# A change to a kernel

A Trainium2 kernel in Tile. Each change is traced through the code before it is run; then its result is given, and at the end why.

## The inputs

From the reference program:

~~~python
kernel_name = 'mk_seq_preln_d1_jaxref_r4_85541d'
_drawn_inputs = setup_inputs
def setup_inputs(seed: int=0):
    np.random.seed(seed)
    _w = jnp.asarray
    def _L0_attn_setup():
        import jax, jax.numpy as jnp
        import numpy as np
        B, T, D, H = (64, 128, 256, 256)
        key = jax.random.key(seed)
        k1, k2, k3 = jax.random.split(key, 3)
        scale = 0.02
        return {'x': jax.random.normal(k1, (B, T, D), dtype=jnp.float32), 'Wi': jax.random.normal(k2, (H, D), dtype=jnp.float32) * scale, 'bi': jnp.zeros((H,), dtype=jnp.float32), 'Wh': jax.random.normal(k3, (H, H), dtype=jnp.float32) * scale, 'bh': jnp.zeros((H,), dtype=jnp.float32)}
    _L0_attn_in = _L0_attn_setup()
    def _L0_ffn_setup():
        import jax, jax.numpy as jnp
        import numpy as np
        B, T, D = (4, 512, 256)
        H, DH, E, SEL = (8, 64, 5, 2)
        def _topk_mask(logits, k):
            _, idx = jax.lax.top_k(logits, k)
            return jnp.sum(jax.nn.one_hot(idx, logits.shape[-1], dtype=logits.dtype), axis=-2)
        key = jax.random.key(seed)
        ks = jax.random.split(key, 7)
        s = 0.02
        x = jax.random.normal(ks[0], (B, T, D), dtype=jnp.float32)
        Wq = jax.random.normal(ks[1], (D, H * DH), dtype=jnp.float32) * s
        Wk = jax.random.normal(ks[2], (D, H * DH), dtype=jnp.float32) * s
        Ws = jax.random.normal(ks[3], (D, H * E), dtype=jnp.float32) * s
        Wd = jax.random.normal(ks[4], (D, H * E), dtype=jnp.float32) * s
        Wv = jax.random.normal(ks[5], (E, D, DH), dtype=jnp.float32) * s
        Wo = jax.random.normal(ks[6], (E, DH, D), dtype=jnp.float32) * s
        return {'x': x, 'Wq': Wq, 'Wk': Wk, 'Ws': Ws, 'Wd': Wd, 'Wv': Wv, 'Wo': Wo}
    _L0_ffn_in = _L0_ffn_setup()
    _d = {'L0_attn_x': _L0_attn_in['x'], 'L0_attn_Wi': _L0_attn_in['Wi'], 'L0_attn_bi': _L0_attn_in['bi'], 'L0_attn_Wh': _L0_attn_in['Wh'], 'L0_attn_bh': _L0_attn_in['bh'], 'L0_ffn_Wq': _L0_ffn_in['Wq'], 'L0_ffn_Wk': _L0_ffn_in['Wk'], 'L0_ffn_Ws': _L0_ffn_in['Ws'], 'L0_ffn_Wd': _L0_ffn_in['Wd'], 'L0_ffn_Wv': _L0_ffn_in['Wv'], 'L0_ffn_Wo': _L0_ffn_in['Wo']}
    _x0 = _d['L0_attn_x']
    _d['L0_attn_x'] = jax.random.normal(jax.random.fold_in(jax.random.key(seed), 1), (2, 2048, 256), dtype=_x0.dtype)
    del _x0
    return _d
def setup_inputs(seed=0):
    import zlib
    import numpy as np
    out = dict(_drawn_inputs(seed))
    spreads = {'L0_attn_bi': (0.0, 0.1), 'L0_attn_bh': (0.0, 0.1)}
    factors = {'L0_ffn_Wq': 8.0,
     'L0_ffn_Wk': 8.0,
     'L0_ffn_Ws': 7.448,
     'L0_ffn_Wd': 5.795,
     'L0_ffn_Wv': 2.752,
     'L0_ffn_Wo': 2.773}
    for name, (base, spread) in spreads.items():
        noise = np.random.default_rng([zlib.crc32(name.encode()), seed]).standard_normal(out[name].shape)
        drawn = base * np.exp(spread * noise) if base else spread * noise
        out[name] = jnp.asarray(drawn.astype(out[name].dtype))
    for name, factor in factors.items():
        out[name] = (out[name] * factor).astype(out[name].dtype)
    return out
~~~

## The kernel

This version passes the check below.

~~~python
from contextlib import ExitStack
import concourse.bass as bass
import concourse.tile as tile
from concourse import mybir
from concourse.masks import make_identity
from concourse._compat import with_exitstack
F32 = mybir.dt.float32
I32 = mybir.dt.int32
AF = mybir.ActivationFunctionType
ALU = mybir.AluOpType
AX = mybir.AxisListType
P = 128
EPS = 1e-5
PSUM = bass.MemoryType.PSUM
@with_exitstack
def rnn_then_switchhead_kernel(
    ctx: ExitStack,
    tc: tile.TileContext,
    x: bass.AP,
    WiT: bass.AP,
    bi: bass.AP,
    WhT: bass.AP,
    bh: bass.AP,
    Wq: bass.AP,
    Wk: bass.AP,
    Ws: bass.AP,
    Wd: bass.AP,
    Wv: bass.AP,
    Wo: bass.AP,
    out: bass.AP,
):
    nc = tc.nc
    B, T, D = x.shape
    E, _, DH = Wv.shape
    H = Wq.shape[1] // DH
    KC = D // P
    NCH = T // P
    NP = H // 2
    QB = 512
    NQ = T // QB
    QS = QB // P
    ED = E * DH
    HE = H * E
    SCALE = float(DH) ** -0.5
    const = ctx.enter_context(tc.tile_pool(name="const", bufs=1))
    keep = ctx.enter_context(tc.tile_pool(name="keep", bufs=1))
    early = ctx.enter_context(tc.tile_pool(name="early", bufs=1))
    rw = ctx.enter_context(ExitStack())
    rconst = rw.enter_context(tc.tile_pool(name="rconst", bufs=1))
    xt = []
    for c in range(NCH):
        t = rconst.tile([P, B, D], F32, tag=f"x{c}", name=f"x{c}")
        xt.append(t)
    dram = ctx.enter_context(tc.tile_pool(name="dram", bufs=1, space=bass.MemoryType.DRAM))
    x1d = dram.tile([NCH, P, B, D], F32, name="x1d")
    yd = dram.tile([B, T // 512, P, 4, E, DH], F32, name="yd")
    xvd = dram.tile([B, NCH // 4, P, 4, DH, E], F32, name="xvd")
    def load_x(c):
        nc.sync.dma_start(
            out=xt[c], in_=x.rearrange("b (n s) d -> s n b d", s=NCH)[c]
        )
    load_x(0)
    wi = rconst.tile([P, KC, D], F32, name="wi")
    wh = rconst.tile([P, KC, D], F32, name="wh")
    bias = rconst.tile([P, 2, KC], F32, name="bias")
    bsum = rconst.tile([P, KC], F32, name="bsum")
    nc.scalar.dma_start(out=wi, in_=WiT.rearrange("(c p) h -> p c h", p=P))
    nc.scalar.dma_start(out=wh, in_=WhT.rearrange("(c p) h -> p c h", p=P))
    with nc.allow_non_contiguous_dma(reason="two columns of biases"):
        nc.scalar.dma_start(out=bias[:, 0, :], in_=bi.rearrange("(c p) -> p c", p=P))
        nc.scalar.dma_start(out=bias[:, 1, :], in_=bh.rearrange("(c p) -> p c", p=P))
    ident = const.tile([P, P], F32, name="ident")
    make_identity(nc, ident)
    for c in range(1, NCH):
        load_x(c)
    wsd = const.tile([P, KC, 2 * HE], F32, name="wsd")
    nc.scalar.dma_start(out=wsd[:, :, 0:HE], in_=Ws.rearrange("(c p) g -> p c g", p=P))
    nc.scalar.dma_start(out=wsd[:, :, HE:], in_=Wd.rearrange("(c p) g -> p c g", p=P))
    wq = const.tile([P, KC, H * DH], F32, name="wq")
    wk = const.tile([P, KC, H * DH], F32, name="wk")
    wv = const.tile([P, KC, E, DH], F32, name="wv")
    wo = const.tile([P, (ED + P - 1) // P, D], F32, name="wo")
    nc.sync.dma_start(out=wq, in_=Wq.rearrange("(c p) h -> p c h", p=P))
    nc.sync.dma_start(out=wk, in_=Wk.rearrange("(c p) h -> p c h", p=P))
    for kc in range(KC):
        nc.sync.dma_start(
            out=wv[:, kc], in_=Wv[:, kc * P : (kc + 1) * P, :].rearrange("e p k -> p e k")
        )
    wo_rows = Wo.rearrange("e k d -> (e k) d")
    o_chunks = [(i, min(P, ED - i)) for i in range(0, ED, P)]
    nc.vector.memset(wo[:, len(o_chunks) - 1, :], 0.0)
    for i, (r0, n) in enumerate(o_chunks):
        nc.sync.dma_start(out=wo[0:n, i, :], in_=wo_rows[r0 : r0 + n, :])
    ones32 = const.tile([P, 32], F32, name="ones32")
    nc.vector.memset(ones32, 1.0)
    ramp = const.tile([P, E], F32, name="ramp")
    for e in range(E):
        nc.vector.memset(ramp[:, e : e + 1], float(e))
    xn2T = keep.tile([P, KC, B, T], F32, name="xn2T")
    gates_all = keep.tile([P, NCH, B, 2 * HE], F32, name="gates_all")
    ps_m = ctx.enter_context(tc.tile_pool(name="ps_m", bufs=2, space=PSUM))
    def misc(shape, nm):
        return ps_m.tile(shape, F32, tag="m", name=nm)
    heads = [(b, h) for b in range(B) for h in range(H)]
    HC = NCH // 2
    k_of, q_of = {}, {}
    def keys(i, part):
        b, h = heads[i]
        if part == 0:
            k_of[i] = early.tile([P, HC, P], F32, tag="k", bufs=2, name=f"k{i}")
        pk = misc([P, HC // 2, P], f"pk{i}_{part}")
        c0 = part * HC
        xc = xn2T[:, :, b, :].rearrange("p k (c o n) -> p k c o n", o=2, n=P)
        for kc in range(KC):
            for o in range(2):
                for g in range(0, DH, 32):
                    at_col = o * DH + g
                    nc.tensor.matmul(
                        pk[at_col : at_col + 32],
                        lhsT=wk[:, kc, h * DH + g : h * DH + g + 32],
                        rhs=xc[:, kc, c0 // 2 : (c0 + HC) // 2, o, :],
                        start=kc == 0,
                        stop=kc == KC - 1,
                        tile_position=(0, at_col),
                    )
        nc.scalar.copy(k_of[i][:, c0 // 2 : (c0 + HC) // 2, :], pk)
    def queries(i, part):
        b, h = heads[i]
        pq = misc([P, QB], f"pq{i}_{part}")
        for kc in range(KC):
            for o in range(2):
                n = 2 * part + o
                for g in range(0, DH, 32):
                    at_col = o * DH + g
                    nc.tensor.matmul(
                        pq[at_col : at_col + 32, :],
                        lhsT=wq[:, kc, h * DH + g : h * DH + g + 32],
                        rhs=xn2T[:, kc, b, n * QB : (n + 1) * QB],
                        start=kc == 0,
                        stop=kc == KC - 1,
                        tile_position=(0, at_col),
                    )
        q = early.tile([P, QB], F32, tag="q", bufs=2, name=f"q{i}_{part}")
        qs = early.tile([P, QB], F32, tag="qs", bufs=2, name=f"qs{i}_{part}")
        nc.scalar.mul(q, pq, SCALE)
        nc.sync.dma_start(out=qs[0:DH, :], in_=q[DH:P, :])
        nc.sync.dma_start(out=qs[DH:P, :], in_=q[0:DH, :])
        q_of[i, 2 * part] = (q, qs)
        q_of[i, 2 * part + 1] = (qs, q)
    def stats(pool, mv, src, nm):
        st = pool.tile([P, 6], F32, tag="ln_st", name=f"st{nm}")
        nc.vector.bn_stats(st, src)
        nc.vector.bn_aggr(mv, st)
    def guess(pool, mv, n, nm):
        neg = pool.tile([P, n], F32, tag=f"ln_m{n}", name=f"m{nm}")
        nc.vector.tensor_scalar(neg, mv[:, :, 0], -1.0, None, ALU.mult)
        v = pool.tile([P, n], F32, tag=f"ln_v{n}", name=f"v{nm}")
        nc.vector.tensor_scalar(v, mv[:, :, 1], EPS, None, ALU.add)
        half = pool.tile([P, n], I32, tag=f"ln_i{n}", name=f"i{nm}")
        nc.vector.tensor_scalar(half, v.bitcast(I32), 1, None, ALU.logical_shift_right)
        y = pool.tile([P, n], I32, tag=f"ln_y{n}", name=f"y{nm}")
        nc.vector.tensor_scalar(y, half, -1.0, float(0x5F3759DF), ALU.mult, ALU.add)
        return neg, v, y.bitcast(F32)
    def newton(pool, v, y, n, steps, nm):
        for k in steps:
            a = pool.tile([P, n], F32, tag=f"ln_a{n}", name=f"a{nm}_{k}")
            nc.vector.scalar_tensor_tensor(a, y, -0.5, y, ALU.mult, ALU.mult)
            h = pool.tile([P, n], F32, tag=f"ln_h{n}", name=f"h{nm}_{k}")
            nc.vector.tensor_tensor(h, a, v, ALU.mult)
            z = pool.tile([P, n], F32, tag=f"ln_z{n}", name=f"z{nm}_{k}")
            nc.vector.scalar_tensor_tensor(z, h, 1.5, y, ALU.add, ALU.mult)
            y = z
        return y
    def scales(pool, mv, n, nm):
        neg, v, y = guess(pool, mv, n, nm)
        return neg, newton(pool, v, y, n, range(3), nm)
    def normalize(dst, src, neg, y, k, eng=nc.gpsimd):
        eng.tensor_scalar(
            dst, src, neg[:, k : k + 1], y[:, k : k + 1], ALU.add, ALU.mult
        )
    def choose(pool, b, c0, n, half, nm, logits):
        gl = gates_all[:, c0 : c0 + n, b, half * HE : (half + 1) * HE]
        g = gl.rearrange("p c (h e) -> p c h e", e=E)
        nc.scalar.copy(logits, gl)
        g0 = logits.rearrange("p c (h e) -> p c h e", e=E)
        rank = pool.tile([P, n, H, E], F32, tag="rank", bufs=1, name=f"rank{nm}")
        nc.gpsimd.tensor_copy(
            rank.rearrange("p c h e -> p (c h) e"),
            ramp.unsqueeze(1).to_broadcast([P, n * H, E]),
        )
        if not half:
            sg = pool.tile([P, n, HE], F32, tag="sg", bufs=2, name=f"sg{nm}")
            nc.scalar.activation(sg, gl, AF.Tanh, scale=0.5)
        later = []
        for d in range(1, E):
            a = pool.tile([P, n, H, E - d], F32, tag=f"later{d}", bufs=1 + (d > 1), name=f"lt{nm}_{d}")
            nc.vector.tensor_tensor(a, g0[:, :, :, d:E], g[:, :, :, 0 : E - d], ALU.is_gt)
            later.append(a)
        def count(d):
            lo, hi = rank[:, :, :, 0 : E - d], rank[:, :, :, d:E]
            nc.gpsimd.tensor_tensor(lo, lo, later[d - 1], ALU.add)
            nc.gpsimd.tensor_tensor(hi, hi, later[d - 1], ALU.subtract)
        def take():
            rank_ = rank.rearrange("p c h e -> p c (h e)")
            if half:
                nc.gpsimd.tensor_scalar(gl, rank_, 1.5, None, ALU.is_lt)
                return
            nc.gpsimd.tensor_scalar(sg, sg, 0.5, 0.5, ALU.mult, ALU.add)
            nc.gpsimd.tensor_scalar(rank_, rank_, 1.5, None, ALU.is_lt)
            nc.gpsimd.tensor_tensor(gl, rank_, sg, ALU.mult)
        return [lambda d=d: count(d) for d in range(1, E)] + [take]
    S = NCH
    NS = P
    NEWTON = 3
    rst = rw.enter_context(tc.tile_pool(name="rst", bufs=1))
    xi = rst.tile([P, KC, S, B, NS], F32, name="xi")
    hs = rst.tile([P, KC, S, B, NS], F32, name="hs")
    ends = rst.tile([P, KC, B, NS + 1], F32, name="ends")
    ones = rst.tile([P, 1], F32, name="ones")
    nc.gpsimd.memset(ends, 0.0)
    nc.gpsimd.memset(ones, 1.0)
    with tc.tile_pool(name="prep", bufs=3) as pp, tc.tile_pool(
        name="lna", bufs=3
    ) as lnp, tc.tile_pool(name="ps_xi", bufs=3, space=PSUM) as ps_xi, tc.tile_pool(
        name="ps_t", bufs=3, space=PSUM
    ) as ps_t, tc.manual_schedule():
        norm_of, turned = {}, {}
        def measure(c0, n):
            mv = pp.tile([P, n * B, 2], F32, tag=f"mv{n}", name=f"mva{c0}")
            for c in range(c0, c0 + n):
                for b in range(B):
                    stats(lnp, mv[:, (c - c0) * B + b, :], xt[c][:, b, :], f"a{c}_{b}")
            neg, y = scales(lnp, mv, n * B, f"a{c0}")
            for c in range(c0, c0 + n):
                norm_of[c] = neg, y, (c - c0) * B
        def turn_in(c):
            neg, y, k = norm_of.pop(c)
            xn = pp.tile([P, B, D], F32, tag="xn", bufs=2, name=f"xn{c}")
            tp = ps_t.tile([P, KC, B, P], F32, tag="tp", name=f"tpa{c}")
            for b in range(B):
                normalize(xn[:, b, :], xt[c][:, b, :], neg, y, k + b)
                for kc in range(KC):
                    nc.tensor.transpose(tp[:, kc, b, :], xn[:, b, kc * P : (kc + 1) * P], ident)
            turned[c] = pp.tile([P, KC, B, P], F32, tag="xnT", bufs=2, name=f"xnT{c}")
            nc.scalar.copy(turned[c], tp)
        def project_in(c):
            xnT = turned.pop(c)
            for mc in range(KC):
                px = ps_xi.tile([P, B, P], F32, tag="px", name=f"px{c}_{mc}")
                for kc in range(KC):
                    nc.tensor.matmul(
                        px.rearrange("p b n -> p (b n)"),
                        lhsT=wi[:, kc, mc * P : (mc + 1) * P],
                        rhs=xnT[:, kc].rearrange("p b n -> p (b n)"),
                        start=kc == 0,
                        stop=kc == KC - 1,
                    )
                nc.scalar.activation(xi[:, mc, c], px, AF.Identity, bias=bsum[:, mc : mc + 1])
        groups, c0 = [], 0
        for n in (1, 1, 2, 3, 4, 5):
            groups.append((c0, n))
            c0 += n
        assert c0 == NCH
        measure(*groups.pop(0))
        nc.vector.tensor_tensor(bsum, bias[:, 0, :], bias[:, 1, :], ALU.add)
        for c in range(NCH):
            while groups and groups[0][0] <= c + 2:
                measure(*groups.pop(0))
            if c == 0:
                turn_in(0)
                project_in(0)
            if c + 1 < NCH:
                turn_in(c + 1)
            if c:
                project_in(c)
    TOL = 4 * 2.0**-23
    GC = NCH // 2
    SKIP = 3
    EARLY = S - 1
    sp = rw.enter_context(tc.tile_pool(name="step", bufs=3))
    lnp = rw.enter_context(tc.tile_pool(name="ln", bufs=2))
    ps_t = ctx.enter_context(ExitStack())
    pst = ps_t.enter_context(tc.tile_pool(name="ps_tb", bufs=2, space=PSUM))
    mv2 = [sp.tile([P, GC, 2], F32, tag=f"mv{g}", bufs=1, name=f"mvb{g}") for g in range(2)]
    tp_of, root_of = {}, {}
    def step(nm, s, prev, h, ps_h):
        for b in range(B):
            if prev is None:
                for mc in range(KC):
                    nc.scalar.activation(h[:, mc, b, :], xi[:, mc, s, b, :], AF.Tanh)
                continue
            pre = sp.tile([P, KC, NS], F32, tag=f"pre{b}", name=f"pre{nm}_{s}_{b}")
            for mc in range(KC):
                ph = ps_h.tile([P, NS], F32, tag=f"ph{b}_{mc}", name=f"ph{nm}_{s}_{b}_{mc}")
                for kc in range(KC):
                    nc.tensor.matmul(
                        ph,
                        lhsT=wh[:, kc, mc * P : (mc + 1) * P],
                        rhs=prev(kc, b),
                        start=kc == 0,
                        stop=kc == KC - 1,
                    )
                nc.vector.tensor_tensor(pre[:, mc, :], ph, xi[:, mc, s, b, :], ALU.add)
                nc.scalar.activation(h[:, mc, b, :], pre[:, mc, :], AF.Tanh)
    def run(nm, from_zero, keep_states, ps_h, beside=None):
        prev = None if from_zero else (lambda kc, b: ends[:, kc, b, 0:NS])
        for s in range(SKIP if from_zero else 0, S):
            if keep_states:
                h = hs[:, :, s]
            elif s == S - 1:
                h = ends[:, :, :, 1:]
            else:
                h = sp.tile([P, KC, B, NS], F32, tag="h", name=f"h{nm}_{s}")
            step(nm, s, prev, h, ps_h)
            if beside:
                beside(s)
            prev = lambda kc, b, h=h: h[:, kc, b, :]
    def turn_back(c, nm, eng=None):
        tp = pst.tile([P, B, KC, P], F32, tag="tp", name=f"tpb{nm}{c}")
        for b in range(B):
            for kc in range(KC):
                nc.tensor.transpose(tp[:, b, kc, :], hs[:, kc, c, b, :], ident)
        tp = tp.rearrange("p b c d -> p b (c d)")
        if eng is nc.vector:
            nc.vector.tensor_tensor(xt[c], xt[c], tp, ALU.add)
        else:
            hv = sp.tile([P, B, D], F32, tag="hv", bufs=2, name=f"hv{nm}{c}")
            nc.scalar.copy(hv, tp)
            nc.gpsimd.tensor_tensor(xt[c], xt[c], hv, ALU.add)
        nc.sync.dma_start(out=x1d[c], in_=xt[c])
    def stats_back(c, nm):
        stats(lnp, mv2[c // GC][:, c % GC, :], xt[c][:, 0, :], f"b{nm}{c}")
    def roots(mv, n, nm, pool=lnp, split=False):
        ps = misc([P, 4, n], f"rt{nm}")
        m, v, z = ps[:, 0], ps[:, 1], (ps[:, 2], ps[:, 3])
        r = pool.tile([P, 6, n], F32, tag=f"root{n}", bufs=2 if pool is lnp else 1, name=f"root{nm}")
        half, a, i = r[:, 3], r[:, 4], r[:, 5].bitcast(I32)
        nc.vector.tensor_scalar(m, mv[:, :, 0], -1.0, None, ALU.mult)
        nc.vector.tensor_scalar(v, mv[:, :, 1], EPS, None, ALU.add)
        nc.vector.tensor_scalar(half, v, -0.5, None, ALU.mult)
        nc.vector.tensor_scalar(i, v.bitcast(I32), 1, None, ALU.logical_shift_right)
        y = z[0]
        nc.vector.tensor_scalar(y.bitcast(I32), i, -1.0, float(0x5F3759DF), ALU.mult, ALU.add)
        nc.vector.tensor_copy(r[:, 0], m)
        yield
        for k in range(NEWTON):
            if y is None:
                z = misc([P, 2, n], f"ru{nm}")
                y = z[:, 0]
                nc.vector.tensor_copy(y, r[:, 1])
                z = y, z[:, 1]
            nc.vector.tensor_tensor(a, half, y, ALU.mult)
            nc.vector.tensor_tensor(a, a, y, ALU.mult)
            o = z[1] if y is z[0] else z[0]
            nc.vector.scalar_tensor_tensor(o, a, 1.5, y, ALU.add, ALU.mult)
            y = o
            if split and k == 0:
                nc.vector.tensor_copy(r[:, 1], y)
                y = None
            yield
        nc.vector.tensor_copy(r[:, 1], y)
        nc.vector.tensor_tensor(r[:, 2], r[:, 0], y, ALU.mult)
        yield r[:, 0], r[:, 1], r[:, 2]
    def norm_back(c, nm, eng):
        neg, y, off = root_of[c // GC]
        xn = sp.tile([P, 2, D], F32, tag="xn2", bufs=GC // 2, name=f"xn2{nm}_{c}")
        for o in range(2):
            x1, k = xt[c + o][:, 0, :], c % GC + o
            if eng[o] is nc.scalar:
                nc.scalar.activation(
                    xn[:, o, :], x1, AF.Identity, bias=off[:, k : k + 1], scale=y[:, k : k + 1]
                )
            else:
                normalize(xn[:, o, :], x1, neg, y, k, eng[o])
        return xn
    def turn_norm(c, xn, nm):
        tp = pst.tile([P, KC, 2, P], F32, tag="tp", name=f"tpc{nm}{c}")
        for o in range(2):
            for kc in range(KC):
                nc.tensor.transpose(tp[:, kc, o, :], xn[:, o, kc * P : (kc + 1) * P], ident)
        nc.scalar.copy(
            xn2T[:, :, 0, c * P : (c + 2) * P], tp.rearrange("p k o n -> p k (o n)")
        )
    pool2 = (nc.gpsimd, nc.gpsimd)
    xn_of = {}
    def beside(s):
        if s >= 1:
            turn_back(s - 1, "b")
        if s >= 2:
            stats_back(s - 2, "b")
        if s == GC + 2:
            root_of["todo"] = roots(mv2[0], GC, "b")
            next(root_of["todo"])
            next(root_of["todo"])
        if s == GC + 3:
            next(root_of["todo"])
            next(root_of["todo"])
        if s == GC + 4:
            *_, root_of[0] = root_of["todo"]
        if s >= GC + 4:
            c = 2 * (s - GC - 4)
            xn_of[c] = norm_back(c, "b", (nc.scalar, nc.gpsimd))
    def logits(c0, nm, between=None):
        pg = misc([P, 4, 2 * HE], f"pg{nm}{c0}")
        for c in range(c0, c0 + 4):
            for kc in range(KC):
                nc.tensor.matmul(
                    pg[:, c - c0, :],
                    lhsT=xn2T[:, kc, 0, c * P : (c + 1) * P],
                    rhs=wsd[:, kc, :],
                    start=kc == 0,
                    stop=kc == KC - 1,
                )
            if between and c == c0 + 1:
                between()
        nc.scalar.copy(gates_all[:, c0 : c0 + 4, 0, :], pg)
    with tc.tile_pool(name="ps_h", bufs=1, space=PSUM) as ps_h:
        with tc.manual_schedule():
            run("a", True, False, ps_h)
            run("b", False, True, ps_h, beside)
            N = KC * B * NS
            off = sp.tile([P, KC, B, NS], F32, tag="off", bufs=1, name="off")
            nc.vector.tensor_tensor(off, hs[:, :, S - 1], ends[:, :, :, 1:], ALU.subtract)
            good = sp.tile([P, KC, B, NS], F32, tag="good", bufs=1, name="good")
            nc.vector.tensor_scalar(good, off, TOL, None, ALU.is_le)
            nc.vector.scalar_tensor_tensor(good, off, -TOL, good, ALU.is_ge, ALU.mult)
            count = sp.tile([P, 1], F32, tag="count", bufs=1, name="count")
            nc.vector.tensor_reduce(count, good.rearrange("p c b n -> p (c b n)"), AX.X, ALU.add)
            turn_norm(0, xn_of.pop(0), "b")
            turn_back(S - 1, "b", nc.vector)
            for c in range(2, GC, 2):
                turn_norm(c, xn_of.pop(c), "b")
            pc = misc([1, 1], "pc")
            logits(
                0, "b",
                lambda: nc.tensor.matmul(pc, lhsT=count, rhs=ones, start=True, stop=True),
            )
            stats_back(EARLY - 1, "b")
            again = sp.tile([1, 1], I32, tag="again", bufs=1, name="again")
            nc.vector.tensor_scalar(again, pc, float(P * N) - 0.5, None, ALU.is_lt)
        flag = nc.values_load(again[0:1, 0:1], min_val=0, max_val=1)
        with tc.If(flag > 0):
            for c in range(S):
                load_x(c)
            with tc.For_i(0, NS - 1, 1):
                nc.vector.tensor_copy(ends[:, :, :, 1:], hs[:, :, S - 1])
                run("c", False, True, ps_h)
            for c in range(S):
                turn_back(c, "c")
                if c < EARLY:
                    stats_back(c, "c")
            *_, root_of[0] = roots(mv2[0], GC, "c")
            for c in range(0, GC, 2):
                turn_norm(c, norm_back(c, "c", pool2), "c")
            logits(0, "c")
    with tc.manual_schedule():
        stats_back(S - 1, "d")
        *_, root_of[1] = roots(mv2[1], GC, "d")
        for c in range(GC, S, 2):
            xn_of[c] = norm_back(c, "d", (nc.vector, nc.gpsimd))
        queries(0, 0)
        keys(0, 0)
        logits(4, "d")
        for c in range(GC, S, 2):
            turn_norm(c, xn_of.pop(c), "d")
    ps_t.close()
    rw.close()
    U_T = NCH // 4
    LAG = U_T + 2
    RING = (LAG + 4, LAG + 3)
    big = ctx.enter_context(tc.tile_pool(name="big", bufs=1))
    ap = ctx.enter_context(tc.tile_pool(name="attn", bufs=2))
    four = ctx.enter_context(tc.tile_pool(name="four", bufs=1))
    ps_s = ctx.enter_context(tc.tile_pool(name="ps_s", bufs=2, space=PSUM))
    ps_o = ctx.enter_context(tc.tile_pool(name="ps_o", bufs=1, space=PSUM))
    units = [(i, n) for i in range(len(heads)) for n in range(NQ)]
    NT = len(units) * U_T
    v_of, xq_of, y_of = {}, {}, {}
    ring, m_of, mm_of, mx_of, top_of, o_of, den_of = {}, {}, {}, {}, {}, {}, {}
    def by_quarters(dst, b, c, w):
        for kc in range(KC):
            for g in range(0, P, 32):
                nc.tensor.matmul(
                    dst[g : g + 32],
                    lhsT=xn2T[:, kc, b, c * P + g : c * P + g + 32],
                    rhs=w[:, kc],
                    start=kc == 0,
                    stop=kc == KC - 1,
                    tile_position=(0, g),
                )
    def experts(b, c):
        pv = misc([P, E, DH], f"pv{b}_{c}")
        by_quarters(pv.rearrange("p e k -> p (e k)"), b, c, wv.rearrange("p c e k -> p c (e k)"))
        xw = ap.tile([P, DH, E], F32, tag="xw", bufs=2, name=f"xw{b}_{c}")
        nc.scalar.copy(xw, pv.rearrange("p e k -> p k e"))
        nc.sync.dma_start(out=xvd[b, c // 4, :, c % 4], in_=xw)
    def first_experts(c):
        part = c // 4
        if c % 4 == 0:
            tag = ("y", "y", "xq", "pro")[part]
            xq_of[0, part] = four.tile([P, 4, DH, E], F32, tag=tag, bufs=1 + (tag == "y"), name=f"xf{part}")
        xq = xq_of[0, part]
        pv = ps_o.tile([P, E, DH], F32, tag="d", name=f"pvf{c}") if c % 2 else misc([P, E, DH], f"pvf{c}")
        by_quarters(pv.rearrange("p e k -> p (e k)"), 0, c, wv.rearrange("p c e k -> p c (e k)"))
        nc.scalar.copy(xq[:, c % 4], pv.rearrange("p e k -> p k e"))
        if c % 4 == 3:
            nc.sync.dma_start(out=xvd[0, part], in_=xq)
    def fetch(i, part):
        xq = four.tile([P, 4, DH, E], F32, tag="xq", bufs=1, name=f"xq{i}_{part}")
        nc.sync.dma_start(out=xq, in_=xvd[heads[i][0], part])
        xq_of[i, part] = xq
    def mix(i, part):
        b, h = heads[i]
        if part == 0:
            v_of[i] = ap.tile([P, NCH, DH], F32, tag="v", name=f"v{i}")
        w = gates_all[:, 4 * part : 4 * part + 4, b, h * E : (h + 1) * E]
        wp = misc([P, 4, E], f"wp{i}_{part}")
        nc.vector.tensor_copy(wp, w)
        xq = xq_of[i, part]
        nc.vector.tensor_tensor(
            xq, xq, wp.unsqueeze(2).to_broadcast([P, 4, DH, E]), ALU.mult
        )
    def mix_sum(i, part):
        xq = xq_of.pop((i, part))
        nc.vector.tensor_reduce(v_of[i][:, 4 * part : 4 * part + 4, :], xq, AX.X, ALU.add)
    def scores(t):
        i, n = units[t // HC]
        c = t % HC
        ss = ps_s.tile([P, 2, QB], F32, tag="s", name=f"s{t}")
        for o in range(2):
            half = slice(o * DH, (o + 1) * DH)
            nc.tensor.matmul(
                ss[:, o, :],
                lhsT=k_of[i][half, c, :],
                rhs=q_of[i, n][o][half, :],
                start=True,
                stop=True,
            )
        return ss
    def stage(t, ss):
        p = ap.tile([P, 2, QB], F32, tag=f"p{t % 2}", bufs=RING[t % 2], name=f"p{t}")
        nc.scalar.copy(p, ss)
        ring[t] = p
    def largest(t, ss):
        u, c = t // HC, t % HC
        if c == 1:
            m_of[u] = ap.tile([P, 2, QB], F32, tag="mx", bufs=1, name=f"m{u}")
        m = m_of[u]
        if c != HC - 2:
            nc.vector.tensor_tensor(m, ss, ring[t - 1] if c == 1 else m, ALU.max)
            return
        half = misc([P, QB], f"mh{u}")
        nc.vector.tensor_tensor(half, ss[:, 0, :], m[:, 0, :], ALU.max)
        nc.vector.tensor_tensor(m[:, 1, :], ss[:, 1, :], m[:, 1, :], ALU.max)
        mm_of[u] = ap.tile([P, QB], F32, tag="mm", bufs=1, name=f"mm{u}")
        nc.vector.tensor_tensor(mm_of[u], half, m[:, 1, :], ALU.max)
        m_of.pop(u)
    def turn_max(u):
        pm = misc([P, QS, P], f"pm{u}")
        mm = mm_of.pop(u)
        for s in range(QS):
            nc.tensor.transpose(pm[:, s, :], mm[:, s * P : (s + 1) * P], ident)
        mx_of[u] = (pm, ap.tile([P, QS], F32, tag="mq", name=f"mq{u}"))
    def reduce_max(u):
        pm, mq = mx_of[u]
        nc.vector.tensor_reduce(mq, pm, AX.X, ALU.max)
    def spread_max(u):
        _, mq = mx_of.pop(u)
        if u == len(units) - 1:
            pt = ps_s.tile([P, 2, QB], F32, tag="s", name=f"pt{u}")[:, 0, :]
            pt = pt.rearrange("p (s q) -> p s q", q=P)
        else:
            pt = misc([P, QS, P], f"pt{u}")
        for s in range(QS):
            nc.tensor.transpose(pt[:, s, :], mq[:, s : s + 1].to_broadcast([P, P]), ident)
        pt = pt.rearrange("p s q -> p (s q)")
        top_of[u] = (pt, ap.tile([P, QB], F32, tag="top", name=f"top{u}"))
        nc.scalar.copy(top_of[u][1], pt)
    def subtract(t):
        u, c = t // HC, t % HC
        p = ring[t]
        last = u == len(units) - 1 and c % 2 == 0
        eng, top = (nc.vector, top_of[u][0]) if c < 2 or last else (nc.gpsimd, top_of[u][1])
        eng.tensor_tensor(p, p, top.unsqueeze(1).to_broadcast([P, 2, QB]), ALU.subtract)
    def exponential(t):
        nc.scalar.activation(ring[t], ring[t], AF.Exp)
    def products(t):
        u, c = t // HC, t % HC
        i, _ = units[u]
        if c == 0:
            o_of[u] = ps_o.tile([P, QB], F32, tag="o", name=f"o{u}")
        for o in range(2):
            for g in range(0, DH, 32):
                at_col = o * DH + g
                nc.tensor.matmul(
                    o_of[u][at_col : at_col + 32, :],
                    lhsT=v_of[i][:, 2 * c + o, g : g + 32],
                    rhs=ring[t][:, o, :],
                    start=c == 0,
                    stop=c == HC - 1,
                    tile_position=(0, at_col),
                )
    def fold(t):
        nc.gpsimd.dma_start(out=ring[t], in_=ring.pop(t + 1), accum_op=ALU.add)
    def sums(t, t1, first, last):
        u = t // HC
        if first:
            den_of[u] = ps_o.tile([P, QB], F32, tag="d", name=f"d{u}")
        for g in range(4):
            nc.tensor.matmul(
                den_of[u][32 * g : 32 * (g + 1), :],
                lhsT=ones32,
                rhs=ring[(t, t1)[g // 2]][:, g % 2, :],
                start=first,
                stop=last,
                tile_position=(0, 32 * g),
            )
        ring.pop(t)
        ring.pop(t1)
    def take(u):
        o = o_of.pop(u)
        os = ap.tile([P, QB], F32, tag="os", bufs=1, name=f"os{u}")
        nc.scalar.copy(os[0:DH, :], o[0:DH, :])
        nc.vector.tensor_tensor(os[0:DH, :], o[DH:P, :], os[0:DH, :], ALU.add)
        o_of["s", u] = os
    def take_sums(u):
        d, os = den_of.pop(u), o_of["s", u]
        nc.scalar.copy(os[DH:P, :], d[DH:P, :])
        nc.vector.tensor_tensor(os[DH:P, :], d[0:DH, :], os[DH:P, :], ALU.add)
    def weigh(u):
        i, n = units[u]
        b, h = heads[i]
        os = o_of.pop(("s", u))
        po = misc([P, QS, P], f"po{u}")
        for s in range(QS):
            nc.tensor.transpose(po[:, s, :], os[:, s * P : (s + 1) * P], ident)
        den = ap.tile([P, QS], F32, tag="den", name=f"den{u}")
        nc.vector.tensor_reduce(
            den, po.rearrange("p s (g r) -> p s g r", r=32)[:, :, 2:4, 0], AX.X, ALU.add
        )
        rec = po[:, :, DH + 1 : DH + 2]
        nc.vector.reciprocal(rec, den.unsqueeze(2))
        mask = gates_all[:, n * QS : (n + 1) * QS, b, HE + h * E : HE + (h + 1) * E]
        mr = ap.tile([P, QS, E], F32, tag="mr", name=f"mr{u}")
        nc.vector.tensor_tensor(mr, rec.to_broadcast([P, QS, E]), mask, ALU.mult)
        return po, mr
    def masked(dst, po, mr, s, n):
        nc.vector.tensor_tensor(
            dst,
            po[:, s : s + n, 0:DH].unsqueeze(2).to_broadcast([P, n, E, DH]),
            mr[:, s : s + n].unsqueeze(3).to_broadcast([P, n, E, DH]),
            ALU.mult,
        )
    def close(u):
        i, n = units[u]
        b, h = heads[i]
        po, mr = weigh(u)
        pr = four.tile([P, QS, E, DH], F32, tag="pro", bufs=1, name=f"pro{u}")
        masked(pr, po, mr, 0, QS)
        o_of["p", u] = pr
    def fetch_y(u):
        i, n = units[u]
        b, _ = heads[i]
        y_of[b, n] = four.tile([P, QS, E, DH], F32, tag="y", bufs=2, name=f"y{b}_{n}")
        nc.sync.dma_start(out=y_of[b, n], in_=yd[b, n])
    def close_last(u):
        i, n = units[u]
        b, _ = heads[i]
        po, mr = weigh(u)
        y = y_of[b, n]
        pr = four.tile([P, QS, E, DH], F32, tag="pro", bufs=1, name=f"pro{u}")
        for s in range(QS):
            masked(pr[:, s : s + 1], po, mr, s, 1)
            nc.vector.tensor_tensor(y[:, s], y[:, s], pr[:, s], ALU.add)
    def gather(u):
        i, n = units[u]
        b, h = heads[i]
        pr = o_of.pop(("p", u))
        if h == 0:
            nc.sync.dma_start(out=yd[b, n], in_=pr)
        elif h < H - 1:
            nc.gpsimd.dma_start(out=yd[b, n], in_=pr, accum_op=ALU.add)
        else:
            y = y_of[b, n]
            nc.gpsimd.tensor_tensor(y, y, pr, ALU.add)
    yT_of = {"n": 0}
    yT_all = [big.tile([P, len(o_chunks), P], F32, name=f"yT{k}") for k in range(2)]
    for yT in yT_all:
        nc.gpsimd.memset(yT[:, len(o_chunks) - 1, :], 0.0)
    def turn_out(b, c):
        yf = y_of[b, c // QS][:, c % QS].rearrange("p e k -> p (e k)")
        py = misc([P, len(o_chunks), P], f"py{b}_{c}")
        for k, (r0, m) in enumerate(o_chunks):
            nc.tensor.transpose(py[0:m, k, :], yf[:, r0 : r0 + m], ident)
        yT = yT_all[yT_of["n"] % 2]
        yT_of["n"] += 1
        full = sum(m == P for _, m in o_chunks)
        nc.scalar.copy(yT[:, 0:full, :], py[:, 0:full, :])
        for k, (r0, m) in enumerate(o_chunks):
            if m < P:
                nc.scalar.copy(yT[0:m, k, :], py[0:m, k, :])
        z = ap.tile([P, D], F32, tag="z", name=f"z{b}_{c}")
        nc.sync.dma_start(out=z, in_=x1d[c, :, b, :])
        yT_of[b, c] = (yT, z)
    def project_out(b, c):
        yT, z = yT_of.pop((b, c))
        pz = misc([P, D], f"pz{b}_{c}")
        for k, (r0, m) in enumerate(o_chunks):
            for g in range(0, P, 32):
                nc.tensor.matmul(
                    pz[g : g + 32],
                    lhsT=yT[:, k, g : g + 32],
                    rhs=wo[:, k, :],
                    start=k == 0,
                    stop=k == len(o_chunks) - 1,
                    tile_position=(0, g),
                )
        nc.vector.tensor_tensor(z, pz, z, ALU.add)
        nc.sync.dma_start(out=out[b].rearrange("(n s) d -> s n d", s=NCH)[c], in_=z)
    late = {}
    def load_late(b, c):
        late["x", c] = ap.tile([P, D], F32, tag="xl", name=f"xl{b}_{c}_{len(late)}")
        nc.sync.dma_start(out=late["x", c], in_=x1d[c, :, b, :])
    def stats_late(b, c):
        if c == 0:
            late["mv"] = ap.tile([P, NCH, 2], F32, tag="mvl", bufs=1, name=f"mvl{b}")
        stats(ap, late["mv"][:, c, :], late["x", c], f"l{b}_{c}")
    def scales_late(b, part):
        if part == 0:
            late["r"] = roots(late["mv"], NCH, f"l{b}", ap, True)
            next(late["r"])
            next(late["r"])
        else:
            *_, late["s"] = late["r"]
    def normalize_late(b, c):
        normalize(late["x", c], late["x", c], *late["s"][:2], c)
    def turn_late(b, c):
        tp = misc([P, KC, P], f"tpl{b}_{c}")
        for kc in range(KC):
            nc.tensor.transpose(tp[:, kc, :], late["x", c][:, kc * P : (kc + 1) * P], ident)
        nc.scalar.copy(xn2T[:, :, b, c * P : (c + 1) * P], tp)
    def logits_late(b, c):
        pg = misc([P, 2 * HE], f"pgl{b}_{c}")
        by_quarters(pg, b, c, wsd)
        nc.scalar.copy(gates_all[:, c, b, :], pg)
    def logits_first(c0):
        pg = misc([P, 4, 2 * HE], f"pgf{c0}")
        for c in range(c0, c0 + 4):
            for kc in range(KC):
                nc.tensor.matmul(
                    pg[:, c - c0, :],
                    lhsT=xn2T[:, kc, 0, c * P : (c + 1) * P],
                    rhs=wsd[:, kc, :],
                    start=kc == 0,
                    stop=kc == KC - 1,
                )
        nc.scalar.copy(gates_all[:, c0 : c0 + 4, 0, :], pg)
    def gates(b, part, half, at_once):
        logits = misc([P, HC, HE], f"lg{b}_{part}_{half}")
        todo = choose(ap, b, part * HC, HC, half, f"{b}_{part}_{half}", logits)
        for f in todo if at_once else ():
            f()
        late["c"] = [] if at_once else todo
    def gates_go_on():
        late["c"].pop(0)()
    before, first_behind, behind = {}, {}, {}
    def at(table, T, f, *a):
        table.setdefault(T, []).append(lambda: f(*a))
    H_T = NQ * U_T
    for part in range(2):
        at(behind, part, logits_first, HC + 4 * part)
    for part in range(2):
        at(behind, 1 + part, gates, 0, part, 0, True)
        at(behind, 4 + 6 * part, gates, 0, part, 1, False)
        for k in range(E):
            at(behind, 5 + 6 * part + k, gates_go_on)
    for i, (b, h) in enumerate(heads):
        T0 = i * H_T
        if i == 0:
            at(before, 0, keys, 0, 1)
            for c in range(NCH):
                at(behind, (c + 2) // 3, first_experts, c)
        else:
            at(before, T0 - 2 * U_T + 2, keys, i, 0)
            at(before, T0 - 2 * U_T + 3, queries, i, 0)
            at(before, T0 - U_T + 2, keys, i, 1)
        at(before, T0 + 2, queries, i, 1)
        for part in range(4):
            if i == 0:
                at(behind, (3, 5, 6, 7)[part], mix, i, part)
                at(behind, (3, 5, 6, 7)[part], mix_sum, i, part)
            else:
                T = max(T0 + U_T * (part - 3) + 2, LAG + 2)
                at(behind, T - 1, fetch, i, part)
                at(behind, T, mix, i, part)
                at(before, T + 1, mix_sum, i, part)
        if h == H - 3 and b + 1 < B:
            for c in range(NCH):
                T = T0 + c // 2 * U_T + 1
                at(before if c % 2 else behind, T + c % 2, experts, b + 1, c)
    for b in range(1, B):
        T0 = (b - 1) * H * H_T + 2 * LAG + 3
        for c in range(NCH):
            T = T0 + c // 2 * U_T
            at(behind, T - 2 + c % 2, load_late, b, c)
            at(behind, T, stats_late, b, c)
        T0 += NCH // 2 * U_T
        for part in range(2):
            at(behind, T0 + 3, scales_late, b, part)
            T0 += U_T
        for c in range(NCH):
            T = T0 + c // 2 * U_T + c % 2
            at(behind, T - 2, load_late, b, c)
            at(behind, T, normalize_late, b, c)
            at(behind, T + 2, turn_late, b, c)
            at(behind if c % 2 else before, T + 3, logits_late, b, c)
        T0 += 2 * NCH + U_T
        for part in range(2):
            for half in range(2):
                at(behind, T0, gates, b, part, half, False)
                for k in range(E):
                    at(behind, T0 + 1 + k, gates_go_on)
                T0 += 2 * U_T
        assert T0 <= b * H * H_T
    for u, (i, n) in enumerate(units):
        b, h = heads[i]
        T1 = (u + 1) * U_T
        at(first_behind, T1, spread_max, u)
        outs = [(b, n * QS + s) for s in range(QS)]
        if u == len(units) - 1:
            outs = [(b, c) for c in range(n * QS - QS, n * QS + QS)]
            todo = [(turn_out, *outs[0])]
            for k, o in enumerate(outs):
                todo += [(turn_out, *x) for x in outs[k + 1 : k + 2]] + [(project_out, *o)]
            at(behind, T1 + LAG - 1, fetch_y, u)
            for x in todo[:3] + [(take_sums, u), (close_last, u)] + todo[3:]:
                at(behind, T1 + LAG, *x)
            continue
        at(behind, T1 + LAG + 1, take_sums, u)
        at(behind, T1 + LAG + 2, close, u)
        at(behind, T1 + LAG + 3, gather, u)
        if h == H - 1:
            at(behind, T1 + LAG, fetch_y, u)
            if u < len(units) - 2:
                T = T1 + LAG + 4
                for o, t, p in zip(outs, (0, 1, 3, 3), (1, 2, 3, 4)):
                    at(before if o[1] % QS == 2 else behind, T + t, turn_out, *o)
                    at(behind if o[1] % QS == 2 else before, T + p, project_out, *o)
    with tc.manual_schedule():
        for T in range(NT + LAG + 1):
            new = (2 * T, 2 * T + 1) if T < NT else ()
            sub = [t for t in (2 * (T - LAG + 1), 2 * (T - LAG + 1) + 1) if 0 <= t < 2 * NT]
            old = [t for t in (2 * (T - LAG), 2 * (T - LAG) + 1) if 0 <= t < 2 * NT]
            u_old = (T - LAG) // U_T - 1
            done = (T - LAG) % U_T == 0 and 0 <= u_old < len(units)
            fresh = sub and sub[0] % HC == 0
            if done:
                take(u_old)
            if old:
                exponential(old[1])
            ss = [scores(t) for t in new]
            if new:
                stage(new[0], ss[0])
            if T % U_T == 0:
                if new:
                    stage(new[1], ss[1])
                if 0 < T <= NT:
                    turn_max(T // U_T - 1)
                    reduce_max(T // U_T - 1)
                if new:
                    largest(new[1], ss[1])
            elif new:
                largest(new[1], ss[1])
                stage(new[1], ss[1])
            if fresh:
                subtract(sub[0])
            if T % U_T and new:
                largest(new[0], ss[0])
            if fresh:
                subtract(sub[1])
            if sub and not fresh:
                subtract(sub[0])
            k = T - LAG
            if 0 < k < NT - U_T + 1:
                fold(2 * (k - 1))
            if sub and not fresh:
                subtract(sub[1])
            for f in before.pop(T, []):
                f()
            for t in old:
                products(t)
            if 3 <= k and k % 2 and k - 3 < NT - U_T:
                t = 2 * (k - 3)
                sums(t, t + 2, t % HC == 0, t % HC != 0)
            if NT - 2 <= k < NT:
                t0 = 2 * (NT - U_T)
                for t in range(t0, t0 + 4, 2) if k == NT - 2 else ():
                    sums(t, t + 1, t == t0, False)
                sums(2 * k, 2 * k + 1, False, k == NT - 1)
            if sub:
                exponential(sub[0])
            for f in first_behind.pop(T, []) + behind.pop(T, []):
                f()
        assert not before and not behind and not first_behind
def kernel(
    L0_attn_x,
    L0_attn_Wi,
    L0_attn_bi,
    L0_attn_Wh,
    L0_attn_bh,
    L0_ffn_Wq,
    L0_ffn_Wk,
    L0_ffn_Ws,
    L0_ffn_Wd,
    L0_ffn_Wv,
    L0_ffn_Wo,
):
    import numpy as np
    import concourse.bacc as bacc
    from concourse.bass_utils import run_bass_kernel_spmd
    ins = {
        "x": L0_attn_x,
        "WiT": np.asarray(L0_attn_Wi).T,
        "bi": L0_attn_bi,
        "WhT": np.asarray(L0_attn_Wh).T,
        "bh": L0_attn_bh,
        "Wq": L0_ffn_Wq,
        "Wk": L0_ffn_Wk,
        "Ws": L0_ffn_Ws,
        "Wd": L0_ffn_Wd,
        "Wv": L0_ffn_Wv,
        "Wo": L0_ffn_Wo,
    }
    nc = bacc.Bacc("TRN2", target_bir_lowering=False, num_devices=1)
    arrays, args = {}, []
    for name, a in ins.items():
        a = np.ascontiguousarray(a)
        arrays[f"in_{name}"] = a
        args.append(
            nc.dram_tensor(f"in_{name}", a.shape, mybir.dt.from_np(a.dtype), kind="ExternalInput").ap()
        )
    o = nc.dram_tensor("out_0", tuple(L0_attn_x.shape), F32, kind="ExternalOutput").ap()
    with tile.TileContext(nc) as tc:
        rnn_then_switchhead_kernel(tc, *args, o)
    r = run_bass_kernel_spmd(nc, [arrays], core_ids=[0])
    return r.results[0]["out_0"]
~~~

## The check

Each version is built for the chip and then run in the instruction-level simulator with its race detector on. The run must end, and the outputs must be finite and agree with the reference within bounds. A version can fail by a data race, a semaphore race, a deadlock, NaN or inf, wrong values, a read of memory that it has not written, or a refusal by the build. The simulator fills memory that was never written with NaN and refuses most reads of bytes that still belong to an earlier tile. Tile gives a tile its slot at its first write; tiles of one tag take their slots in the order in which the code first writes them, while other ready work may be reordered; a deadlock over slots is found when the kernel is built.

## Change 1, to the kernel above

~~~diff
--- before.py
+++ after.py
@@ -663,7 +663,7 @@
         b, _ = heads[i]
         y_of[b, n] = four.tile([P, QS, E, DH], F32, tag="y", bufs=2, name=f"y{b}_{n}")
         nc.sync.dma_start(out=y_of[b, n], in_=yd[b, n])
-    def close_last(u):
+    def close_parts(u, outs=()):
         i, n = units[u]
         b, _ = heads[i]
         po, mr = weigh(u)
@@ -672,6 +672,12 @@
         for s in range(QS):
             masked(pr[:, s : s + 1], po, mr, s, 1)
             nc.vector.tensor_tensor(y[:, s], y[:, s], pr[:, s], ALU.add)
+            if outs:
+                turn_out(*outs[s], True)
+            if outs and s:
+                project_out(*outs[s - 1])
+        if outs:
+            project_out(*outs[-1])
     def gather(u):
         i, n = units[u]
         b, h = heads[i]
@@ -687,9 +693,13 @@
     yT_all = [big.tile([P, len(o_chunks), P], F32, name=f"yT{k}") for k in range(2)]
     for yT in yT_all:
         nc.gpsimd.memset(yT[:, len(o_chunks) - 1, :], 0.0)
-    def turn_out(b, c):
+    def turn_out(b, c, spare=False):
         yf = y_of[b, c // QS][:, c % QS].rearrange("p e k -> p (e k)")
-        py = misc([P, len(o_chunks), P], f"py{b}_{c}")
+        if spare:
+            py = ps_s.tile([P, 2, QB], F32, tag="s", name=f"py{b}_{c}")[:, 0, : len(o_chunks) * P]
+            py = py.rearrange("p (k n) -> p k n", n=P)
+        else:
+            py = misc([P, len(o_chunks), P], f"py{b}_{c}")
         for k, (r0, m) in enumerate(o_chunks):
             nc.tensor.transpose(py[0:m, k, :], yf[:, r0 : r0 + m], ident)
         yT = yT_all[yT_of["n"] % 2]
@@ -828,24 +838,32 @@
         at(first_behind, T1, spread_max, u)
         outs = [(b, n * QS + s) for s in range(QS)]
         if u == len(units) - 1:
-            outs = [(b, c) for c in range(n * QS - QS, n * QS + QS)]
-            todo = [(turn_out, *outs[0])]
-            for k, o in enumerate(outs):
-                todo += [(turn_out, *x) for x in outs[k + 1 : k + 2]] + [(project_out, *o)]
-            at(behind, T1 + LAG - 1, fetch_y, u)
-            for x in todo[:3] + [(take_sums, u), (close_last, u)] + todo[3:]:
-                at(behind, T1 + LAG, *x)
+            at(behind, T1 + LAG - 2, fetch_y, u)
+            at(behind, T1 + LAG, take_sums, u)
             continue
         at(behind, T1 + LAG + 1, take_sums, u)
+        if h == H - 1:
+            at(behind, T1 + LAG, fetch_y, u)
+        if u == len(units) - 2:
+            at(behind, T1 + LAG + 1, close_parts, u)
+            continue
         at(behind, T1 + LAG + 2, close, u)
+        if u == len(units) - 3:
+            at(behind, T1 + LAG + 2, gather, u)
+            continue
         at(behind, T1 + LAG + 3, gather, u)
         if h == H - 1:
-            at(behind, T1 + LAG, fetch_y, u)
-            if u < len(units) - 2:
-                T = T1 + LAG + 4
-                for o, t, p in zip(outs, (0, 1, 3, 3), (1, 2, 3, 4)):
-                    at(before if o[1] % QS == 2 else behind, T + t, turn_out, *o)
-                    at(behind if o[1] % QS == 2 else before, T + p, project_out, *o)
+            T = T1 + LAG + 4
+            for o, t, p in zip(outs, (0, 1, 3, 3), (1, 2, 3, 4)):
+                at(before if o[1] % QS == 2 else behind, T + t, turn_out, *o)
+                at(behind if o[1] % QS == 2 else before, T + p, project_out, *o)
+    last = [(B - 1, c) for c in range(NCH - 3 * QS, NCH)]
+    for k in range(0, 2 * QS, 2):
+        T = NT + 1 + k // 2 + k // QS
+        for o in last[k : k + 2]:
+            at(behind, T, turn_out, *o, True)
+            at(behind if T == NT + LAG - 1 else before, T + 1, project_out, *o)
+    at(behind, NT + LAG, close_parts, len(units) - 1, last[2 * QS :])
     with tc.manual_schedule():
         for T in range(NT + LAG + 1):
             new = (2 * T, 2 * T + 1) if T < NT else ()
~~~

### Trace

1. The diff, hunk by hunk.
- `close_last` becomes `close_parts(u, outs=())`. It uses tags `pro` and `y`, and optionally calls `turn_out(..., True)` and `project_out` between its four parts.
- `turn_out` gains `spare`. Its PSUM tile then comes from `ps_s` tag `s` (2 slots of 2 banks) instead of `misc`.
- The tables for units 61, 62 and 63 change: `fetch_y(63)` moves, `close_parts(62)` replaces close and gather, and `gather(61)` moves one trip earlier.
- A new list `last` schedules turn_out and project_out for c = 4..11, then `close_parts(63, last[8:])`. The buffers involved are `yT_all` (2 fixed tiles), tag `z`, tag `y` and tag `s`.

2. Constants. B=2, NCH=16, QS=4, H=8, NQ=4, so there are 64 units. U_T=4, NT=256 and LAG=6, so the loop runs T=0..262. Units 60..63 are (b=1, h=7, n=0..3). Their T1 = 4(u+1) is 244, 248, 252 and 256.

3. Table trips at the end.
- Unit 60: fetch_y 250, take_sums 251, close 252, gather 253.
- Unit 61: fetch_y 254, take_sums 255, close and gather 256, in that insertion order.
- Unit 62: fetch_y 258, take_sums then close_parts at 259.
- Unit 63: fetch_y 260, take_sums 262.
- `T = NT + 1 + k // 2 + k // QS` gives 257, 258, 260, 261 for k=0, 2, 4, 6. The matching project_outs are before 258, before 259, before 261 and behind 262.

No key exceeds 262. At 262 the list order is take_sums(63), project c10, project c11, close_parts(63). The final assertion on empty tables holds.

4. Does tag `y` (bufs=2) have a slot for each fetch? y62 at 258 follows the last read of y60, which is turn_out c3 at behind 257. y63 at 260 follows the last reads of y61, c6 and c7 at behind 258. `yd[1, 3]` was last accumulated by unit 59's gather at 249. The fetches are served.

5. Is the `pro` slot (bufs=1) safe? close(61) and gather(61) both run at 256, and `pro` is next written at 259 by close_parts(62), then at 262. The earlier reader, the GpSimd add, stands before it in code. For unit 62 no gather is scheduled, but close_parts adds into `y` itself, so no `("p", u)` entry is missing.

6. Does the spare PSUM tile collide with the last unit's `pt`? `spread_max(63)` takes an `s` slot at 256, and `top_of[u][0]` is read by VectorE until T=260 (c=6, t=510). That leaves one slot for the py tiles at 257 and 258. py4 is released by turn_out's own scalar copies before py5 is written, so one slot suffices if a free slot is picked.

Strict rotation would have py5 wait for the T=260 subtract. However, the original code already holds `pt0` in tag `m` at T=4 while `gates`, `first_experts(10)` and `first_experts(12)` each take an `m` tile. Under rotation that would put PE behind a T=5 subtract that follows T=5's `largest`. Allocation from free slots is therefore what lets that code build, and py5 gets py4's slot.

7. Shapes of the spare tile. `[:, 0, : 3*128]` is 384 fp32 in one 2 KiB bank, and the view is [128, 3, 128]. TensorE writes it and ScalarE reads it, which is legal.

8. The yT and z pairs. Each turn_out does `yT = yT_all[yT_of["n"] % 2]` and allocates `z = ap.tile([P, D], F32, tag="z", ...)`. Pool `attn` has bufs=2, so there are two z slots. Both are held until project_out has read `yT` and stored `z` with `nc.sync.dma_start(out=out[b]..., in_=z)`. Thus at most two turn_outs may stand open. Is that kept where unit 60's schedule meets the new list?

9. Unit 60 still reaches the zip loop, since u is neither 61, 62 nor 63 and h=7. T = 244+6+4 = 254.
- c0: turn behind 254, project before 255.
- c1: turn behind 255, project before 256.
- c2 (c % 4 == 2): turn before 257, project behind 257.
- c3: t=3, p=4, so turn behind 257 and project before 258.

The new list's k=0 adds turn_out c4 and turn_out c5 at behind 257, and their projects at before 258.

10. Written in order, with insertion order within each list:
- before 257: turn c2
- behind 257: project c2, turn c3, turn c4, turn c5
- before 258: project c3, project c4, project c5

When turn c5 is reached, c3 and c4 are both open. Three are live against two slots. In the old version unit 61's first turn_out was c4 at behind 258, after project c3, so the meeting is new.

11. Following z. z3 and z4 hold both slots. z5's first write is the load `nc.sync.dma_start(out=z, in_=x1d[c, :, b, :])` in turn c5. It needs z3's or z4's release. z3's last accessor is the store in project c3, which is written later and issued on the same sync queue. Under `tc.manual_schedule()` the load stands ahead of that store, so the load waits for the store and the store waits behind the load. The cycle does not depend on timing, and the slot check at build would meet it.

12. Following yT. c3 and c5 have the same parity, so turn c5's scalar copies overwrite c3's transposed rows before project c3 reads them. Even if the store could be moved ahead of the load, the projection for c=3 of batch 1 would use c5's y. That would give finite wrong rows.

13. The other pairs. At 258, project c3, c4, c5 come before turn c6 and c7, leaving two open. They are projected before 259. c8 and c9 open at 260 and close before 261. c10 and c11 open at 261 and close at behind 262, ahead of close_parts(63).

Inside close_parts the order is turn 12, turn 13, project 12, turn 14, project 13, turn 15, project 14, project 15, so never more than two are open. Only T=257 breaks the limit.

14. Weighing. The z slot cycle at T=257 is certain in written order and is found at build, before any value is computed. The yT overwrite would follow only if the scheduler reordered the sync queue around it. The forecast is a deadlock over tag `z`, with wrong values as the second possibility.

Verdict before the run: it deadlocks (chance of passing: 4 in 100).

### Result

The version deadlocked.

~~~text
DeadlockException: Deadlock detected!
Tile z1_5_14210 (needed by I-14211, InstDMACopy from kernel.py::713) is waiting for a slot of tag 'z' of pool 'attn' (bufs=2); all of that tag's slots are held by z1_3_14194, z1_4_14202.
Tile pz1_7_14310 (needed by I-14311, InstMatmult from kernel.py::720) is waiting for a slot of tag 'm' of pool 'ps_m' (bufs=2); all of that tag's slots are held by pz1_5_14249, pz1_6_14295.
If the tiles on a line above must be live at the same time, raise bufs= for their tag or give some of them another tag.
  line 961, in kernel: with tile.TileContext(nc) as tc:
~~~

## Trying a fix

Steps 9 to 11 found this fault: `z1_5` is the load in turn c5 at T=257, and its holders `z1_3`, `z1_4` await project_outs written at before 258. `pz1_7`, held off by `pz1_5` and `pz1_6`, is the same stall further on. Closing unit 60's c3 one trip sooner leaves the new list whole.

~~~diff
--- before.py
+++ after.py
@@ -854,5 +854,5 @@
         at(behind, T1 + LAG + 3, gather, u)
         if h == H - 1:
-            T = T1 + LAG + 4
+            T = T1 + LAG + 4 - (u == len(units) - 4)
             for o, t, p in zip(outs, (0, 1, 3, 3), (1, 2, 3, 4)):
                 at(before if o[1] % QS == 2 else behind, T + t, turn_out, *o)
~~~

Unit 60 now starts at T=253, where its gather is entered in the list before turn c0. It turns c3 at behind 256 and projects it at before 257, so c4 and c5 open with both `z` slots and both `yT` tiles released. `pt62` leaves tag `m` at the 253 subtracts, before py of c0. The later pairs never exceed two. The remaining risk is the tail that the deadlock hid: the `s` slot beside `pt63`, and `close_parts`. Chance of passing: 88 in 100.

The patched version passed the check.

The run confirms that projecting c3 before the new list opens c4 and c5 clears the deadlock, and that the tail behind it passes; the patched version was not run on a chip. The patch cures the fault and leaves the new list whole. It gives up one trip of slack for unit 60: turn c0 now shares trip 253 with the gather it reads. Moving the whole new list one trip later instead would also put c4 after project c3, but it would enter the projects of c10 and c11 at trip 263, which the loop does not reach, so its end would have to be changed as well (not run).

## Why change 1 failed

The rule is that at most two chunks may stand open between `turn_out` and `project_out`. It comes from tag `z` with bufs=2 and from the two tiles of `yT_all`. In the first kernel unit 61's c4 was turned behind 258, after project c3 at before 258, and that order kept the limit. More `z` slots alone would be no cure: in written order c5 still overwrites c3's rows in `yT_all` before their projection (not run).

On a chip. The build stops while the instructions are being ordered, so no program exists and nothing reaches a chip.

The trace in hindsight. Steps 9 to 11 decided it, and they hold.

Step 14 is false where it says the yT overwrite "would follow only if the scheduler reordered the sync queue around it". c5's scalar copies stand before project c3's matmuls in written order, so the overwrite needs no reordering. It is a second fault in the same lines, as step 12 has it. The patched version does not have it, since project c3 (before 257) precedes turn c4 (behind 257).

Step 6 inferred the slot choice from other lines of the kernel. The message bears it out: PE reached project c7, past py1_4 to py1_7, while VectorE was likely held at c5's add, ahead of the T=260 subtract that releases pt63.

To carry over. When chunks are moved to an earlier trip in a hand-ordered schedule, merge the new entries with those the neighbouring unit already has there, and count open chunks against every two-deep buffer: pool slots such as `z` and fixed pairs such as `yT_all`.
